# Decoder tail: feed-forward units started inside the last attention batch, PSUM banks of the tail reassigned, ReLU moved to the scalar engine

A Trainium2 kernel in raw Bass, reviewed for correctness before it was run.

## The reference

~~~python
import numpy as np
import jax
import jax.numpy as jnp
def _softmax(x, axis=-1):
    return jax.nn.softmax(x, axis=axis)
def _gelu(x):
    return jax.nn.gelu(x, approximate=True)
def _silu(x):
    return jax.nn.silu(x)
def _sigmoid(x):
    return jax.nn.sigmoid(x)
def _layernorm(x, axis=-1, eps=1e-05):
    m = jnp.mean(x, axis=axis, keepdims=True)
    v = jnp.var(x, axis=axis, keepdims=True)
    return (x - m) / jnp.sqrt(v + eps)
def _scatter_add(tgt, idx, src, axis=0):
    return tgt.at[idx].add(src)
def _segment_sum(src, seg, n):
    return jax.ops.segment_sum(src, seg, n)
kernel_name = 'mk_decoder_postln_d1_seqx_r8_92580d'
def setup_inputs(seed: int=0):
    np.random.seed(seed)
    _w = jnp.asarray
    def _rec_inputs():
        import jax
        import jax.numpy as jnp
        _rk = jax.random.key(seed)
        x = -0.0002928 + 1 * jax.random.normal(jax.random.fold_in(_rk, 1), (32, 56, 128), jnp.float32)
        _lenS = 56 - jax.random.randint(jax.random.fold_in(_rk, 7), (32,), 0, max(1, 56 // 4) + 1, jnp.int32)
        _lenS2 = 1500 - jax.random.randint(jax.random.fold_in(_rk, 8), (32,), 0, max(1, 1500 // 4) + 1, jnp.int32)
        _ctx_1024P = jax.random.normal(jax.random.fold_in(_rk, 11), (32, 16, 128), jnp.float32)
        _ctx_1024c = jax.random.dirichlet(jax.random.fold_in(_rk, 511), 0.3 * jnp.ones((16,), jnp.float32), (32, 1500))
        _ctx_1024t = jnp.einsum('bsk,bkd->bsd', _ctx_1024c, _ctx_1024P)
        _ctx_1024t = _ctx_1024t * jax.lax.rsqrt(jnp.mean(jnp.square(_ctx_1024t)) + 1e-12) * 0.953939
        ctx_1024 = -1.39393e-06 + 0.999914 * (_ctx_1024t + 0.3 * jax.random.normal(jax.random.fold_in(_rk, 611), (32, 1500, 128), jnp.float32))
        return (x, ctx_1024)
    x, ctx_1024 = _rec_inputs()
    def _L0_attn_setup():
        import jax, jax.numpy as jnp
        import numpy as np
        DIM = 128
        HEADS = 16
        HEAD_DIM = DIM // HEADS
        FEAT = 32
        B, N = (4, 512)
        def _elu1(x):
            return jnp.where(x > 0, x + 1.0, jnp.exp(x))
        key = jax.random.key(seed)
        k_x, k_qkv, k_proj, k_wo, k_bo = jax.random.split(key, 5)
        x = jax.random.normal(k_x, (B, N, DIM), dtype=jnp.float32)
        w_qkv = jax.random.normal(k_qkv, (DIM, 3 * DIM), dtype=jnp.float32) * (1.0 / np.sqrt(DIM))
        proj_matrix = jax.random.normal(k_proj, (HEADS, HEAD_DIM, FEAT), dtype=jnp.float32) * (1.0 / np.sqrt(HEAD_DIM))
        w_out = jax.random.normal(k_wo, (DIM, DIM), dtype=jnp.float32) * (1.0 / np.sqrt(DIM))
        b_out = jax.random.normal(k_bo, (DIM,), dtype=jnp.float32) * 0.01
        return {'x': x, 'w_qkv': w_qkv, 'proj_matrix': proj_matrix, 'w_out': w_out, 'b_out': b_out}
    _L0_attn_all = _L0_attn_setup()
    _L0_attn_in = {k: v for k, v in _L0_attn_all.items() if k in ('w_qkv', 'proj_matrix', 'w_out', 'b_out')}
    del _L0_attn_all
    def _L0_xattn_setup():
        import jax, jax.numpy as jnp
        import numpy as np
        import math
        B, S, D, H = (2, 256, 128, 16)
        DK = D // H
        key = jax.random.key(seed)
        ks = jax.random.split(key, 11)
        s = 1.0 / math.sqrt(D)
        return {'q': jax.random.normal(ks[0], (B, S, D), jnp.float32), 'k': jax.random.normal(ks[1], (B, S, D), jnp.float32), 'v': jax.random.normal(ks[2], (B, S, D), jnp.float32), 'Wq': jax.random.normal(ks[3], (D, D), jnp.float32) * s, 'bq': jax.random.normal(ks[4], (D,), jnp.float32) * s, 'Wk': jax.random.normal(ks[5], (D, D), jnp.float32) * s, 'bk': jax.random.normal(ks[6], (D,), jnp.float32) * s, 'Wv': jax.random.normal(ks[7], (D, D), jnp.float32) * s, 'bv': jax.random.normal(ks[8], (D,), jnp.float32) * s, 'Wo': jax.random.normal(ks[9], (D, D), jnp.float32) * s, 'bo': jax.random.normal(ks[10], (D,), jnp.float32) * s}
    _L0_xattn_all = _L0_xattn_setup()
    _L0_xattn_in = {k: v for k, v in _L0_xattn_all.items() if k in ('Wq', 'bq', 'Wk', 'bk', 'Wv', 'bv', 'Wo', 'bo')}
    del _L0_xattn_all
    def _L0_ffn_setup():
        import jax, jax.numpy as jnp
        import numpy as np
        B, S, D_MODEL, D_FF = (4, 256, 128, 512)
        def _quantum_transform(hidden, theta, w_real, w_imag):
            imag = w_imag * jnp.sin(theta + hidden * 0.1)
            quantum_phase = jnp.cos(theta) * w_real + jnp.sin(theta) * w_imag
            return hidden + quantum_phase * imag * 0.1
        key = jax.random.key(seed)
        ks = jax.random.split(key, 8)
        return {'x': jax.random.normal(ks[0], (B, S, D_MODEL), dtype=jnp.float32), 'W1': jax.random.normal(ks[1], (D_MODEL, D_FF), dtype=jnp.float32) * (1.0 / np.sqrt(D_MODEL)), 'b1': jnp.zeros((D_FF,), dtype=jnp.float32), 'quantum_phases': jax.random.normal(ks[2], (D_FF,), dtype=jnp.float32) * (2.0 * np.pi), 'quantum_weights_real': jax.random.normal(ks[3], (D_FF,), dtype=jnp.float32) * 0.1, 'quantum_weights_imag': jax.random.normal(ks[4], (D_FF,), dtype=jnp.float32) * 0.1, 'W2': jax.random.normal(ks[5], (D_FF, D_MODEL), dtype=jnp.float32) * (1.0 / np.sqrt(D_FF)), 'b2': jnp.zeros((D_MODEL,), dtype=jnp.float32)}
    _L0_ffn_all = _L0_ffn_setup()
    _L0_ffn_in = {k: v for k, v in _L0_ffn_all.items() if k in ('W1', 'b1', 'quantum_phases', 'quantum_weights_real', 'quantum_weights_imag', 'W2', 'b2')}
    del _L0_ffn_all
    return {'x': x, 'ctx_1024': ctx_1024, 'L0_attn_w_qkv': _L0_attn_in['w_qkv'], 'L0_attn_proj_matrix': _L0_attn_in['proj_matrix'], 'L0_attn_w_out': _L0_attn_in['w_out'], 'L0_attn_b_out': _L0_attn_in['b_out'], 'L0_xattn_Wq': _L0_xattn_in['Wq'], 'L0_xattn_bq': _L0_xattn_in['bq'], 'L0_xattn_Wk': _L0_xattn_in['Wk'], 'L0_xattn_bk': _L0_xattn_in['bk'], 'L0_xattn_Wv': _L0_xattn_in['Wv'], 'L0_xattn_bv': _L0_xattn_in['bv'], 'L0_xattn_Wo': _L0_xattn_in['Wo'], 'L0_xattn_bo': _L0_xattn_in['bo'], 'L0_ffn_W1': _L0_ffn_in['W1'], 'L0_ffn_b1': _L0_ffn_in['b1'], 'L0_ffn_quantum_phases': _L0_ffn_in['quantum_phases'], 'L0_ffn_quantum_weights_real': _L0_ffn_in['quantum_weights_real'], 'L0_ffn_quantum_weights_imag': _L0_ffn_in['quantum_weights_imag'], 'L0_ffn_W2': _L0_ffn_in['W2'], 'L0_ffn_b2': _L0_ffn_in['b2']}
def reference(x, ctx_1024, L0_attn_w_qkv, L0_attn_proj_matrix, L0_attn_w_out, L0_attn_b_out, L0_xattn_Wq, L0_xattn_bq, L0_xattn_Wk, L0_xattn_bk, L0_xattn_Wv, L0_xattn_bv, L0_xattn_Wo, L0_xattn_bo, L0_ffn_W1, L0_ffn_b1, L0_ffn_quantum_phases, L0_ffn_quantum_weights_real, L0_ffn_quantum_weights_imag, L0_ffn_W2, L0_ffn_b2):
    import jax
    import jax.numpy as jnp
    def _L0_attn_ref(x, w_qkv, proj_matrix, w_out, b_out):
        import jax, jax.numpy as jnp
        import numpy as np
        DIM = 128
        HEADS = 16
        HEAD_DIM = DIM // HEADS
        FEAT = 32
        B, N = (4, 512)
        def _elu1(x):
            return jnp.where(x > 0, x + 1.0, jnp.exp(x))
        b, n, d = x.shape
        h, hd = (HEADS, HEAD_DIM)
        qkv = x @ w_qkv
        q, k, v = jnp.split(qkv, 3, axis=-1)
        to_heads = lambda t: t.reshape(b, n, h, hd).transpose(0, 2, 1, 3)
        q, k, v = (to_heads(q), to_heads(k), to_heads(v))
        q_proj = _elu1(jnp.einsum('bhnd,hdf->bhnf', q, proj_matrix))
        k_proj = _elu1(jnp.einsum('bhnd,hdf->bhnf', k, proj_matrix))
        kv = jnp.einsum('bhnf,bhnd->bhfd', k_proj, v)
        attn = jnp.einsum('bhnf,bhfd->bhnd', q_proj, kv)
        k_sum = k_proj.sum(axis=2)
        z = 1.0 / (jnp.einsum('bhnf,bhf->bhn', q_proj, k_sum) + 1e-08)
        attn = attn * z[..., None]
        out = attn.transpose(0, 2, 1, 3).reshape(b, n, d)
        return out @ w_out + b_out
    def _L0_xattn_ref(q, k, v, Wq, bq, Wk, bk, Wv, bv, Wo, bo):
        import jax, jax.numpy as jnp
        import numpy as np
        import math
        B, S, D, H = (2, 256, 128, 16)
        DK = D // H
        bs = q.shape[0]
        qh = (q @ Wq.T + bq).reshape(bs, -1, H, DK).transpose(0, 2, 1, 3)
        kh = (k @ Wk.T + bk).reshape(bs, -1, H, DK).transpose(0, 2, 1, 3)
        vh = (v @ Wv.T + bv).reshape(bs, -1, H, DK).transpose(0, 2, 1, 3)
        scores = jnp.einsum('bhqd,bhkd->bhqk', qh, kh) / math.sqrt(DK)
        attn = jax.nn.softmax(scores, axis=-1)
        out = jnp.einsum('bhqk,bhkd->bhqd', attn, vh)
        concat = out.transpose(0, 2, 1, 3).reshape(bs, -1, D)
        return concat @ Wo.T + bo
    def _L0_ffn_ref(x, W1, b1, quantum_phases, quantum_weights_real, quantum_weights_imag, W2, b2):
        import jax, jax.numpy as jnp
        import numpy as np
        B, S, D_MODEL, D_FF = (4, 256, 128, 512)
        def _quantum_transform(hidden, theta, w_real, w_imag):
            imag = w_imag * jnp.sin(theta + hidden * 0.1)
            quantum_phase = jnp.cos(theta) * w_real + jnp.sin(theta) * w_imag
            return hidden + quantum_phase * imag * 0.1
        hidden = jnp.einsum('bsd,df->bsf', x, W1) + b1
        q = _quantum_transform(hidden, quantum_phases, quantum_weights_real, quantum_weights_imag)
        act = jax.nn.relu(q)
        return jnp.einsum('bsf,fd->bsd', act, W2) + b2
    x = _layernorm(x + _L0_attn_ref(x, L0_attn_w_qkv, L0_attn_proj_matrix, L0_attn_w_out, L0_attn_b_out), axis=-1)
    x = _layernorm(x + _L0_xattn_ref(x, ctx_1024, ctx_1024, L0_xattn_Wq, L0_xattn_bq, L0_xattn_Wk, L0_xattn_bk, L0_xattn_Wv, L0_xattn_bv, L0_xattn_Wo, L0_xattn_bo), axis=-1)
    x = _layernorm(x + _L0_ffn_ref(x, L0_ffn_W1, L0_ffn_b1, L0_ffn_quantum_phases, L0_ffn_quantum_weights_real, L0_ffn_quantum_weights_imag, L0_ffn_W2, L0_ffn_b2), axis=-1)
    return x
_drawn_inputs = setup_inputs
def setup_inputs(seed=0):
    import zlib
    import numpy as np
    out = dict(_drawn_inputs(seed))
    spreads = {'L0_ffn_b1': (0.0, 0.1), 'L0_ffn_b2': (0.0, 0.1)}
    factors = {'L0_attn_proj_matrix': 3.079,
     'L0_attn_b_out': 6.353,
     'L0_xattn_bq': 3.242,
     'L0_xattn_bk': 64.0,
     'L0_ffn_quantum_phases': 8.0,
     'L0_ffn_quantum_weights_real': 34.796,
     'L0_ffn_quantum_weights_imag': 8.0}
    for name, (base, spread) in spreads.items():
        noise = np.random.default_rng([zlib.crc32(name.encode()), seed]).standard_normal(out[name].shape)
        drawn = base * np.exp(spread * noise) if base else spread * noise
        out[name] = jnp.asarray(drawn.astype(out[name].dtype))
    for name, factor in factors.items():
        out[name] = (out[name] * factor).astype(out[name].dtype)
    return out
~~~

## The kernel before

This version passed the check below.

Parts that the change does not touch are left out, as marked.

~~~python
from contextlib import ExitStack
import numpy as np
import concourse.bass as bass
from concourse import mybir
F32 = mybir.dt.float32
F16 = mybir.dt.float16
ALU = mybir.AluOpType
ACT = mybir.ActivationFunctionType
AX = mybir.AxisListType
P = 128
B, N, D = 32, 56, 128
S = 1500
H, HD = 16, 8
FEAT = 32
FF = 512
SLOT = 64
QUADS = B // 8
QT = 8 * SLOT
G = 4
GC = 4 * N
HQ = H * N
KP = 125
KT = S // KP
KC = 3
CH = S // KC
MB = HQ // P
NM = MB * KC
HALF = P // 2
PAIR = 2 * N
PART = 2 * HD
SHIFT = 64.0
SHIFTS = float(np.full(2, SHIFT, np.float16).view(np.float32)[0])
PBUF = 4
RING = 4
RING_AT = 3
KVW = 33
SCALE = float(HD) ** -0.5
EPS = 1e-5
ROUND = 1.5 * 2.0 ** 23
INV2PI = float(1.0 / (2.0 * np.pi))
TWO_PI_BELOW = 6.283185
# ... lines 42 to 44 left out
PACK = {}
_at = 0
for _name, _w in (("ident", P), ("wqT", P), ("wkT", P), ("wv", P), ("proj", H * FEAT), ("w_out", P),
                  ("WqT", P), ("bq", 1), ("maskKV", 32), ("rows", 3 * P),
                  ("WkT", P), ("WvT", P), ("WoT", P), ("maskQ", 2), ("maskM", H), ("W1", FF), ("W2", FF),
                  ("bk", 1), ("bv", 1), ("b1", 4), ("theta", 4), ("wr", 4), ("wi", 4)):
    PACK[_name] = (_at, _w)
    _at += _w
PACKW = _at
PACK_FIRST = PACK["WkT"][0]
def wait_past(engine, semaphore, count):
    if not isinstance(count, int) or count > 0:
        engine.wait_ge(semaphore, count)
def words(t):
    return t[:, :, :].rearrange("p g n -> p (g n)").bitcast(F32)
def settle(engine, counter):
    engine.nop().then_inc(counter, 1)
STORE_ORDER = (0, 1, 3, 2)
END_SLOT = 3
END_UNITS = {2: "T", 4: "Z", 5: "Y"}
X2T_STEPS = (2, 4, 6)
FBUF = 4
PROJECT_LAG = 5
AHEAD = 2
ROOT_UNIT = 4
EARLY_M = 7
U1_SHIFT = 3
LATE_STACK = 4
PAIR_KINDS = ("T", "Z", "Y")
VW = 48
M_ORDER = ((3, 0), (0, 0), (4, 0), (1, 0), (5, 0), (2, 0), (6, 0), (0, 1), (4, 1), (3, 1), (1, 1), (5, 1),
           (2, 1), (6, 1), (0, 2), (4, 2), (3, 2), (1, 2), (5, 2), (2, 2), (6, 2))
PAIRS = (1, 3, 5, 7, 10, 12, 14, 17, 19)
SHARED = MB // 2
PLAN = ((("M1", "M1", "M1", "K2"), ("M1", "M1"), ()),
        (("M1", "M1", "V"), ("M1", "M1"), ()),
        (("M1", "K2", "M1", "M1"), (), ("M1", "M1")),
        (("K2",), ("T",), ("X",)),
        (("M2", "V", "Z"), ("M2", "M2"), ()),
        (("M2", "M2", "V", "Y"), ("M2", "M2"), ()))
O_COPY = (0, 1)
def unit_plan(u):
# ... lines 87 to 100 left out
    return steps
def active(kind, s1, s2, before):
    return {"K2": s1, "M2": s1, "T": before, "Z": before, "Y": before}.get(kind, s2)
def ring_slots():
    rounds = [[unit for step in unit_plan(u) for part in step for unit in part] for u in range(2)]
    return [{unit: (k + u * U1_SHIFT) % RING for k, unit in enumerate(units)} for u, units in enumerate(rounds)]
def left_in_ring(slots, u, s1, s2, before):
    left = {}
    for (kind, i), slot in slots[u].items():
# ... lines 110 to 112 left out
EARLY = {
# ... lines 114 to 129 left out
EARLY_BANK = early_banks()
def feature_bank(q, u):
    return 2 + u % (2 if q in EARLY else 4)
def build(nc, ctx_dram, x_dram, pack_dram, out_dram):
    with ExitStack() as stack:
        pack = stack.enter_context(nc.sbuf_tensor("pack", [P, PACKW], F32))
# ... lines 136 to 145 left out
        for name, shape in (("b2_all", [P, P]), ("x_all", [P, QUADS, 4 * D]),
                            ("u_bias", [P, 4]), ("s_coef", [P, 4])):
            shared[name] = stack.enter_context(nc.sbuf_tensor(name, shape, F32))
        psum = stack.enter_context(nc.psum_tensor("psum", [P, 8, 512], F32))
# ... lines 150 to 167 left out
def decoder_block(nc, ctx_dram, x_dram, pack_dram, out_dram, m):
# ... lines 169 to 173 left out
    with ExitStack() as stack:
        def sb(name, shape, dt=F32):
            return stack.enter_context(nc.sbuf_tensor(name, shape, dt))
        def sem(name):
            return stack.enter_context(nc.semaphore(name))
# ... lines 179 to 225 left out
        q_dram = nc.dram_tensor("q_halves", (2, P, B * SLOT), F16, kind="Internal").ap()
        k_dram = nc.dram_tensor("k_halves", (2, 2, P, S), F16, kind="Internal").ap()
# ... lines 228 to 257 left out
        INIT = 2 + 4
# ... lines 259 to 263 left out
        sine, z = (t[:, :, :].rearrange("p g n -> p (g n)").bitcast(F32)[:, 0:FBUF * QT].rearrange(
            "p (f n) -> p f n", f=FBUF) for t in k_stack)
        stats_f, mv_f = sb("stats_f", [P, 4 * QUADS, 6]), sb("mv_f", [P, 2, 4 * QUADS, 2])
        std_f, rstd_f = sb("std_f", [P, 2, 4 * QUADS]), sb("rstd_f", [P, 2, 4 * QUADS])
        ln_stats_done, ln_var, ln_std, ln_rstd = ([sem(f"ln{k}_{what}") for k in (2, 3)]
                                                  for what in ("stats", "var", "std", "rstd"))
        x2_done, x2T_ps, x2T_sb, x2b_done, h_ps = (sem("x2_done"), sem("x2T_ps"), sem("x2T_sb"), sem("x2b_done"),
                                                   sem("h_ps"))
        turns_ready, whole_ready, frac_ready, sine_ready = (sem("turns_ready"), sem("whole_ready"),
                                                            sem("frac_ready"), sem("sine_ready"))
        z_ready, hid_ready, f_ps, y_done, out_ready, stored = (sem("z_ready"), sem("hid_ready"), sem("f_ps"),
                                                               sem("y_done"), sem("out_ready"), sem("stored"))
        UNITS = QUADS * G
        LAST = QUADS - 1
        W1, W2 = w("W1"), w("W2").rearrange("p (g n) -> p g n", g=G)
        out_view = out_dram.rearrange("(q p e) n d -> q e n p d", q=QUADS, e=2)
        X2T_BANK, F_BANKS = banks[5], (banks[4], banks[7])
        scores = banks[0:RING_AT]
        ring = banks[RING_AT:RING_AT + RING]
        O = banks[7]
        PER = {"K1": KC, "K2": KC, "V": KC, "M1": NM, "M2": NM, "X": 1, "T": 1, "Z": 1, "Y": 1}
        DONE = {"K1": k32_done, "K2": k32_done, "V": v_done, "M1": mx_done, "M2": mx_done, "X": m_ready, "T": o_ready, "Z": oT_done,
                "Y": y_added}
        with nc.Block() as block:
            @block.sync
            def _(sp):
                sp.dma_start(pack[:, 0:PACK_FIRST], pack_dram[:, 0:PACK_FIRST]).then_inc(pack_first, 16)
                sp.wait_ge(x_zeroed, 1)
                for e in range(2):
                    sp.dma_start(x_pairs[SLOT * e:SLOT * e + N, 0:4, :], x_view[e, :, 0:4, :]
                                 ).then_inc(x_first, 16)
                sp.dma_start(pack[:, PACK_FIRST:], pack_dram[:, PACK_FIRST:]).then_inc(pack_rest, 16)
# ... lines 296 to 344 left out
                def place_m(n, u):
# ... lines 346 to 349 left out
                    for half in range(2):
# ... lines 351 to 353 left out
                        sp.dma_start(q_diag[u][row:row + 1, at:at + 3 * P].rearrange("o (r c) -> o r c", c=P),
                                     mT[whole, :]).then_inc(m_placed, 16)
                        at = 3 * P * (1 - half)
                        sp.dma_start(q_diag[u][row:row + 1, at:at + HALF], mT[3:4, part]).then_inc(m_placed, 16)
# ... lines 358 to 367 left out
                stack_q(2)
                def body(b, u, s2, s1, load4):
                    if s2:
                        load_k(b + 1, 1 - u)
# ... lines 372 to 395 left out
            def _(pool):
                pool.memset(x_all[:, :, :], 0.0).then_inc(x_zeroed, 1)
                for t, value in ((ones, 1.0), (minus_half, -0.5), (eps_z, 1e-8)):
                    pool.memset(t[:], value).then_inc(consts, 1)
# ... lines 400 to 411 left out
                def add_b_out(q):
# ... lines 413 to 417 left out
                    nc.gpsimd.tensor_tensor(
                        xres[:, :].rearrange("p (a d) -> p a d", a=4), x_quad(q).rearrange("p (a d) -> p a d", a=4),
                        b_all[:, :].rearrange("p (o d) -> p o d", o=1).to_broadcast([P, 4, D]),
                        ALU.add).then_inc(xres_ready, 1)
                def root(q):
                    pool.wait_ge(ln1_var, q + 1)
                    settle(pool, pool_settled)
                    nc.gpsimd.tensor_scalar(std[:, :], mv[:, :, 1], EPS, None, ALU.add).then_inc(ln1_std, 1)
                    pool.wait_ge(ln1_std, q + 1)
                    nc.gpsimd.tensor_tensor(rstd[:, :], std[:, :], minus_half[:, 0:4], ALU.pow).then_inc(ln1_rstd, 1)
# ... lines 428 to 434 left out
                def keep_x1(q):
# ... lines 436 to 438 left out
                    nc.gpsimd.tensor_tensor(
                        x_quad(q).rearrange("p (a d) -> p a d", a=4), x1[:, :].rearrange("p (a d) -> p a d", a=4),
                        c_all[:, :].rearrange("p (o d) -> p o d", o=1).to_broadcast([P, 4, D]),
                        ALU.add).then_inc(x1_kept, 1)
                def split(n, buf, half, i):
                    if i == 0:
# ... lines 445 to 468 left out
                def diag_q(n, u):
# ... lines 470 to 473 left out
                    nc.gpsimd.tensor_tensor(
                        q_diag[u][:, :].rearrange("p (g h n) -> p g h n", g=G, h=2),
                        q.to_broadcast([P, G, 2, N]),
                        w("maskQ").rearrange("p (o h e) -> p o h e", o=1, e=1).to_broadcast([P, G, 2, N]),
                        ALU.mult).then_inc(qd_ready, 1)
                def max_q(n, u):
                    if not isinstance(n, int) or n > 1:
# ... lines 481 to 483 left out
                    nc.gpsimd.tensor_tensor(
                        q_max[u][:, :].rearrange("p (h n) -> p h n", h=H), q.to_broadcast([P, H, N]),
                        w("maskM").rearrange("p (h o) -> p h o", o=1).to_broadcast([P, H, N]),
                        ALU.mult).then_inc(qm_ready, 1)
                copy_x(0)
                pool.wait_ge(pack_rest, 16)
                pool.wait_ge(consts, 1)
                nc.gpsimd.tensor_scalar(bv_all[:, :], ones[:, :], w("bv"), None, ALU.mult).then_inc(bv_ready, 1)
                add_b_out(0)
                for i in range(KC):
# ... lines 494 to 526 left out
                keep_x1(QUADS - 1)
                def body(b, pair, u, s1, s2, fresh=False):
                    if s1 and not fresh:
                        split(b + 2, u, pair + 1, 0)
# ... lines 531 to 555 left out
                def add_b2(q):
                    pool.wait_ge(x2T_ps, q + 1)
                    xs = x_all[:, q, :].rearrange("p (a d) -> p a d", a=4)
                    nc.gpsimd.tensor_tensor(xs, xs, b2_all[:, :].rearrange("p (o d) -> p o d", o=1
                                                                           ).to_broadcast([P, 4, D]),
                                            ALU.add).then_inc(x2b_done, 1)
                root_f(0, 0, 4 * LAST, 1)
                for q in range(LAST):
                    add_b2(q)
                for k in range(UNITS):
                    pool.wait_ge(whole_ready, k + 1)
                    nc.gpsimd.tensor_tensor(turns[:, k % FBUF, :], turns[:, k % FBUF, :], whole[:, k % FBUF, :],
                                            ALU.subtract).then_inc(frac_ready, 1)
                    if k == ROOT_UNIT:
                        root_f(0, 4 * LAST, 4 * QUADS, 2)
# ... lines 571 to 574 left out
            def _(act):
                for i, dst in enumerate((wqp, wkp)):
                    act.wait_ge(fold_ps, i + 1)
                    nc.scalar.copy(dst[:, :], banks[2 + i]).then_inc(fold_sb, 1)
                act.wait_ge(consts, 3)
                act.wait_ge(v_ones, 2)
                def x_T(q):
                    act.wait_ge(xT_ps, q + 1)
                    nc.scalar.copy(xT[:, :], banks[0]).then_inc(xT_sb, 1)
                def front(q, back, ahead):
                    act.wait_ge(v_ps, q + 1)
                    for e in range(2):
                        rows = slice(SLOT * e, SLOT * e + SLOT)
                        nc.scalar.copy(v_s[rows, :, e, 0:32], banks[0][rows, :].rearrange("p (a c) -> p a c", c=32)
                                       ).then_inc(v_sb, 1)
                    for u in range(8):
                        act.wait_ge(feat_ps, q * 8 + u + 1)
                        wait_past(act, feat_done, q * 8 + u - 3)
                        bank = banks[feature_bank(q, u)]
                        nc.scalar.activation(e_buf[:, u % 4, :], bank, ACT.Exp)
# ... lines 595 to 603 left out
                def denominators(q):
                    act.wait_ge(at_ps, q + 1)
                    nc.scalar.activation(den[:, :], banks[7], ACT.Identity, bias=eps_z[:, 0:1]).then_inc(den_done, 1)
                def x1_T(q):
                    act.wait_ge(x1T_ps, q + 1)
                    nc.scalar.copy(x1T[:, :], banks[1]).then_inc(x1T_sb, 1)
                def q_hi(q):
                    act.wait_ge(q_ps, q + 1)
                    nc.scalar.activation(qh[:, bass.ds(q * QT, QT)], banks[1], ACT.Identity,
                                         bias=w("bq")).then_inc(qh_done, 1)
                def exp(b, t):
                    for half in range(2):
                        k = 2 * t + half
                        act.wait_ge(s_ready, b * 2 * KT + k + 1)
                        if half == 0:
                            wait_past(act, pv_done, b * KT + t - PBUF + 1)
                        nc.scalar.activation(probs[0:KP, t % PBUF, half * 2 * GC:(half + 1) * 2 * GC],
                                             scores[k % RING_AT][0:KP, 0:2 * GC], ACT.Exp, scale=SCALE).then_inc(p_ready, 1)
                def v_copy(n, i, u, bank):
                    act.wait_ge(ready["V"], n * 3 + i + 1)
                    if i == 0:
                        wait_past(act, pv_done, (n - 1) * KT)
                    at = 4 * i * G * VW + 8
                    to = v_ext[u][0:KP, at:at + 4 * G * VW].rearrange("p (x a c) -> p x a c", a=2, c=VW // 2)
                    nc.scalar.copy(to[:, :, :, 0:2 * HD],
                                   bank[0:KP, :].rearrange("p (x a c) -> p x a c", a=2, c=2 * HD)).then_inc(v_done, 1)
                def m_copy(n, bank):
                    act.wait_ge(ready["X"], n + 1)
                    wait_past(act, m_placed, n * 64)
                    nc.scalar.copy(mT[:, :], bank.bitcast(F16)[0:MB, 0:P]).then_inc(m_ready, 1)
                def k_copy(n, i, bank):
                    act.wait_ge(ready["K"], n * KC + i + 1)
                    wait_past(act, kl_done, (n - 1) * KC + i + 1)
                    nc.scalar.activation(k32[:, i * CH:(i + 1) * CH], bank[:, 0:CH], ACT.Identity,
                                         bias=w("bk")).then_inc(k32_done, 1)
                def early_copies(units):
                    for kind, n, i in units:
# ... lines 641 to 649 left out
                front(1, True, True)
                act.wait_ge(init, INIT)
                front(2, True, True)
                front(QUADS - 1, True, False)
# ... lines 654 to 657 left out
                early_copies(EARLY["keys"])
                act.wait_ge(turns_in, 1)
                nc.scalar.activation(ang[:, 3:5, :], ang[:, 1:3, :], ACT.Sin, scale=TWO_PI_BELOW).then_inc(sin_done, 1)
                x1_T(QUADS - 1)
                q_hi(QUADS - 1)
                def body(b, u, s1, s2):
                    def copies(units):
                        for kind, i in units:
# ... lines 666 to 668 left out
                            if kind == "X" and s2:
                                m_copy(b + 1, bank)
                            if kind == "K1" and s2:
                                k_copy(b + 1, i, bank)
                            if kind == "K2" and s1:
                                k_copy(b + 2, i, bank)
                    for m, (one, two, three) in enumerate(plans[u]):
                        exp(b, 2 * m)
                        if not s2 and 2 * m in X2T_STEPS:
                            x2_T(X2T_STEPS.index(2 * m))
                        copies(one)
                        exp(b, 2 * m + 1)
                        copies(two + three)
                def x2_T(q):
                    act.wait_ge(x2T_ps, q + 1)
                    nc.scalar.copy(x2T[:, q, :], X2T_BANK).then_inc(x2T_sb, 1)
                for b in range(2):
                    body(b, b % 2, True, True)
                with act.Fori(1, B // 2 - 1) as i:
                    for u in range(2):
                        body(i * 2 + u, u, True, True)
                body(B - 2, 0, False, True)
                body(B - 1, 1, False, False)
                def turn(k):
                    act.wait_ge(h_ps, k + 1)
                    nc.scalar.activation(turns[:, k % FBUF, :], banks[k % G], ACT.Identity,
                                         bias=u_bias[:, k % G:k % G + 1], scale=0.1 * INV2PI).then_inc(turns_ready, 1)
                for k in range(AHEAD):
                    turn(k)
                for k in range(UNITS):
                    act.wait_ge(frac_ready, k + 1)
                    wait_past(act, z_ready, k - FBUF + 1)
                    nc.scalar.activation(sine[:, k % FBUF, :], turns[:, k % FBUF, :], ACT.Sin,
                                         scale=TWO_PI_BELOW).then_inc(sine_ready, 1)
                    if k + AHEAD < UNITS:
                        turn(k + AHEAD)
                    if k == ROOT_UNIT + 2:
                        x2_T(LAST)
            @block.tensor
            def _(pe):
                pe.wait_ge(pack_first, 16)
                for i, name in enumerate(("wqT", "wkT")):
                    nc.tensor.matmul(banks[2 + i], w(name), w("proj"), start=True, stop=True).then_inc(fold_ps, 1)
                pe.wait_ge(consts, 3)
                nc.tensor.matmul(banks[4][:, 0:P], ones[0:1, :], m["b_out_row"], start=True, stop=True)
                nc.tensor.matmul(banks[4][:, P:2 * P], ones[0:1, :], m["b2_row"], start=True,
                                 stop=True).then_inc(row_ps, 1)
                pe.wait_ge(fold_sb, 2)
                pe.wait_ge(row_done, 2)
                def x_T(q):
                    pe.wait_ge(xq_ready, q + 1)
                    for p in range(4):
                        last = nc.tensor.transpose(banks[0][:, p * P:(p + 1) * P], xq[:, p * D:(p + 1) * D], ident)
                    last.then_inc(xT_ps, 1)
                def values(q):
# ... lines 724 to 774 left out
                def queries(q):
                    pe.wait_ge(x1T_sb, q + 1)
                    nc.tensor.matmul(banks[1], w("WqT"), x1T[:, :], start=True, stop=True).then_inc(q_ps, 1)
                def release(before):
                    if before is not None:
                        held, j, k = before
                        pe.wait_ge(DONE[held], k * PER[held] + j + 1)
                def unit(kind, i, n, u, bank, before):
                    release(before)
                    if kind in ("K1", "K2"):
# ... lines 785 to 916 left out
                def body(b, pair, u, s1, s2, before, held):
                    held = dict(held)
                    def go(units):
                        for kind, i in units:
                            if active(kind, s1, s2, before):
                                n, slot = of_batch(kind, b, pair), slots[u][kind, i]
                                if kind in ("M1", "M2") and i in PAIRS:
                                    release(held[slots[u][kind, i + 1]])
                                unit(kind, i, n, u if kind in ("K2", "M2") else 1 - u, ring[slot], held[slot])
                                held[slot] = (kind, i, n)
                    for m, (one, two, three) in enumerate(plans[u]):
                        score(b, 2 * m, u)
                        if not s2 and 2 * m in X2T_STEPS:
                            x2_T(X2T_STEPS.index(2 * m))
                        go(one)
                        score(b, 2 * m + 1, u)
                        go(two)
                        if m:
                            pv(b, 2 * m - 2, u)
                            pv(b, 2 * m - 1, u)
                        elif before:
                            pv(b - 1, KT - 2, 1 - u)
                            pv(b - 1, KT - 1, 1 - u)
                        go(three)
                    if not s2:
                        pv(b, KT - 2, u)
                        pv(b, KT - 1, u)
                def held_by(b, pair, u, s1, s2, before):
                    left = left_in_ring(slots, u, s1, s2, before)
                    return {slot: (kind, i, of_batch(kind, b, pair)) for slot, (kind, i) in left.items()}
                def x2_T(q):
                    pe.wait_ge(x2_done, q + 1)
                    wait_past(pe, x2T_sb, q)
                    for p in range(4):
                        last = nc.tensor.transpose(X2T_BANK[:, p * P:(p + 1) * P], x_all[:, q, p * D:(p + 1) * D],
                                                   ident)
                    last.then_inc(x2T_ps, 1)
                def hidden(k):
                    q, g = divmod(k, G)
                    if g == 0:
                        pe.wait_ge(x2T_sb, q + 1)
                    wait_past(pe, z_ready, k - G + 1)
                    nc.tensor.matmul(banks[g], W1[:, g * P:(g + 1) * P], x2T[:, q, :], start=True,
                                     stop=True).then_inc(h_ps, 1)
                def project(k):
                    q, g = divmod(k, G)
                    pe.wait_ge(hid_ready, k + 1)
                    if g == 0:
                        wait_past(pe, y_done, q - 1)
                    for p in range(4):
                        last = nc.tensor.matmul(F_BANKS[q % 2][:, p * P:(p + 1) * P],
                                                hid[q % 2][:, g, p * P:(p + 1) * P], W2[:, g, :],
                                                start=(g == 0 and p == 0), stop=(g == G - 1), skip_group_check=True)
                    if g == G - 1:
                        last.then_inc(f_ps, 1)
                pe.wait_ge(ql_done, QUADS)
                pe.wait_ge(o_zeroed, 1)
                body(0, 0, 0, True, True, False, {s: held[RING_AT + s] for s in range(RING)})
                body(1, 0, 1, True, True, True, held_by(0, 0, 0, True, True, False))
                with pe.Fori(1, B // 2 - 1) as i:
                    body(i * 2, i, 0, True, True, True, held_by(i * 2 - 1, i - 1, 1, True, True, True))
                    body(i * 2 + 1, i, 1, True, True, True, held_by(i * 2, i, 0, True, True, True))
                last = B // 2 - 1
                body(B - 2, last, 0, False, True, True, held_by(B - 3, last - 1, 1, True, True, True))
                body(B - 1, last, 1, False, False, True, held_by(B - 2, last, 0, False, True, True))
                pe.wait_ge(p_ready, B * 2 * KT)
                for k in range(UNITS + PROJECT_LAG):
                    if k in END_UNITS:
                        unit(END_UNITS[k], 0, B // 2 - 1, 0, ring[END_SLOT], None)
                    if k == ROOT_UNIT + 5:
                        x2_T(LAST)
                    if k < UNITS:
                        hidden(k)
                    if k >= PROJECT_LAG:
                        project(k - PROJECT_LAG)
            @block.vector
            def _(dve):
                dve.memset(v_s[:, :, :, :], 0.0).then_inc(v_zeros, 1)
                dve.wait_ge(v_zeros, 1)
                for e in range(2):
                    dve.memset(v_s[SLOT * e:SLOT * e + N, :, e, 32:33], 1.0).then_inc(v_ones, 1)
                dve.memset(words(k_stack[0]), SHIFTS).then_inc(init, 1)
                dve.wait_ge(row_ps, 1)
                dve.tensor_copy(b_all[:, :], banks[4][:, 0:P]).then_inc(row_done, 1)
                dve.tensor_copy(b2_all[:, :], banks[4][:, P:2 * P]).then_inc(row_done, 1)
                dve.memset(words(k_stack[1]), SHIFTS).then_inc(init, 1)
                dve.memset(c_hl[:, :, :, S:S + 4], 0.0).then_inc(c_zeroed, 1)
                dve.wait_ge(c_row_ps, 1)
                dve.tensor_copy(c_all[:, :], banks[1][:, 0:P]).then_inc(c_row, 1)
                def feature(q, u):
# ... lines 1007 to 1012 left out
                    dve.scalar_tensor_tensor(dst, e_buf[:, u % 4, :], 1.0, relu_buf[:, u % 4, :], ALU.min,
                                             ALU.add).then_inc(feat_done, 1)
                def residual(q):
                    dve.wait_ge(yo_ps, q + 1)
                    dve.wait_ge(xres_ready, q + 1)
                    dve.tensor_tensor(xr[:, :], banks[1], xres[:, :], ALU.add).then_inc(xr_done, 1)
                    dve.wait_ge(xr_done, q + 1)
                    ln_stats(dve, xr, stats, mv, (ln1_stats, ln1_var, dve_settled), q)
# ... lines 1021 to 1023 left out
                def key_values(q, i):
# ... lines 1025 to 1029 left out
                    dve.tensor_tensor(kvd[:, i, :, :, :], src[:, :, :, 32:33].to_broadcast([P, 2, 8, 32]), mask_kv,
                                      ALU.mult).then_inc(kv_sb, 1)
                def q_lo(q):
                    dve.wait_ge(qh_done, q + 1)
                    dve.scalar_tensor_tensor(ql[:, bass.ds(q * QT, QT)], banks[1], w("bq"),
                                             qh[:, bass.ds(q * QT, QT)], ALU.add, ALU.subtract).then_inc(ql_done, 1)
                def attend(q):
                    dve.wait_ge(den_done, q + 1)
                    dve.reciprocal(rden[:, :], den[:, :]).then_inc(rden_done, 1)
                    dve.wait_ge(rden_done, q + 1)
                    dve.tensor_tensor(aT[:, :], banks[6], rden[:, :], ALU.mult).then_inc(aT_done, 1)
                def early_maxima(units):
                    for kind, n, i in units:
# ... lines 1043 to 1067 left out
                for name, hi in (("WkT", WkH), ("WvT", WvH)):
                    dve.tensor_copy(hi[:, :], w(name)).then_inc(split_hi, 1)
                dve.tensor_copy(ident16[:, :], ident).then_inc(init, 1)
                dve.wait_ge(split_hi, 2)
                for name, hi, lo in (("WkT", WkH, WkL), ("WvT", WvH, WvL)):
# ... lines 1073 to 1092 left out
                def m_max(n, i, bank):
# ... lines 1094 to 1097 left out
                    dve.tensor_reduce(mx[:, r * KC + c:r * KC + c + 1], bank[:, 0:CH], AX.X,
                                      ALU.max).then_inc(mx_done, 1)
                def m_row(n):
                    dve.wait_ge(mx_done, (n + 1) * NM)
                    dve.tensor_reduce(mrow[:, :], mx[:, :].rearrange("p (r c) -> p r c", c=KC), AX.X,
                                      ALU.max).then_inc(m_fold, 1)
                    dve.wait_ge(m_fold, n + 1)
                    wait_past(dve, ready["X"], n)
                    dve.tensor_scalar(m16[:, 0:MB], mrow[:, :], -1.0 / SHIFT, None, ALU.mult).then_inc(m_cast, 1)
                def normalise_o(pair, bank):
                    dve.wait_ge(ready["T"], pair + 1)
                    sums = bank.rearrange("p (s j c) -> p s j c", s=4, j=G)
# ... lines 1110 to 1118 left out
                    last.then_inc(o_ready, 1)
                def turn_o(pair, bank):
                    dve.wait_ge(ready["Z"], pair + 1)
                    dve.tensor_copy(oT[:, :], bank[:, 0:P]).then_inc(oT_done, 1)
                def add_y(pair, bank):
                    dve.wait_ge(ready["Y"], pair + 1)
                    xs = x_pairs[:, bass.ds(pair, 1), :].rearrange("p o d -> p (o d)")
                    dve.tensor_tensor(xs, bank[:, 0:D], xs, ALU.add).then_inc(y_added, 1)
                def o_copy(b, u):
                    dve.wait_ge(pv_done, b * KT + KT)
# ... lines 1129 to 1167 left out
                early = range(4 * LAST)
                def body(b, pair, u, s1, s2, before):
                    def reduce(units):
                        for kind, i in units:
                            bank = ring[slots[u][kind, i]]
                            if kind == "M1" and s2:
                                m_max(b + 1, i, bank)
                                if i == NM - 1:
                                    m_row(b + 1)
                                    if not s1:
                                        dve.wait_ge(y_added, 4 * LAST)
                                        stats_of(0, early)
                                        variances(0, early, 1)
# ... lines 1181 to 1184 left out
                            if kind == "Z" and before:
                                turn_o(pair - 1, bank)
                            if kind == "Y" and before:
                                add_y(pair - 1, bank)
                    for m, parts in enumerate(plans[u]):
                        if (m, -1) == O_COPY and before and s2:
                            o_copy(b - 1, 1 - u)
                        for part, units in enumerate(parts):
                            reduce(units)
                            if (m, part) == O_COPY and before and s2:
                                o_copy(b - 1, 1 - u)
                for b in range(2):
                    body(b, 0, b, True, True, b > 0)
                with dve.Fori(1, B // 2 - 1) as i:
                    for u in range(2):
                        body(i * 2 + u, i, u, True, True, True)
                body(B - 2, B // 2 - 1, 0, False, True, True)
                o_copy(B - 2, 0)
                invert_std(0, early, 1)
                for q in range(LAST):
                    normalised(0, q).then_inc(x2_done, 1)
                body(B - 1, B // 2 - 1, 1, False, False, True)
                def rounded(k):
                    dve.wait_ge(turns_ready, k + 1)
                    wait_past(dve, frac_ready, k - FBUF + 1)
                    dve.tensor_scalar(whole[:, k % FBUF, :], turns[:, k % FBUF, :], ROUND, -ROUND, ALU.add,
                                      ALU.add).then_inc(whole_ready, 1)
                def modulated(k):
                    dve.wait_ge(sine_ready, k + 1)
                    dve.scalar_tensor_tensor(z[:, k % FBUF, :], sine[:, k % FBUF, :], s_coef[:, k % G:k % G + 1],
                                             banks[k % G], ALU.mult, ALU.add).then_inc(z_ready, 1)
                def relu(k):
                    dve.wait_ge(z_ready, k + 1)
                    if k % G == 0:
                        wait_past(dve, f_ps, k // G - 1)
                    dve.tensor_scalar(hid[k // G % 2][:, k % G, :], z[:, k % FBUF, :], w("b1")[:, k % G:k % G + 1], 0.0,
                                      ALU.add, ALU.max).then_inc(hid_ready, 1)
                def sum3(q):
                    dve.wait_ge(f_ps, q + 1)
                    dve.wait_ge(x2b_done, q + 1)
                    dve.tensor_tensor(x_all[:, q, :], F_BANKS[q % 2], x_all[:, q, :], ALU.add).then_inc(y_done, 1)
                    dve.wait_ge(y_done, q + 1)
                    pairs = range(4 * q, 4 * q + 4)
                    stats_of(1, pairs)
                    variances(1, pairs, q + 1)
                last_pair, last_quad = B // 2 - 1, range(4 * LAST, 4 * QUADS)
                o_copy(B - 1, 1)
                for k in range(AHEAD):
                    rounded(k)
                normalise_o(last_pair, ring[END_SLOT])
                for k in range(UNITS):
                    modulated(k)
                    if k + AHEAD < UNITS:
                        rounded(k + AHEAD)
                    relu(k)
                    if k == 0:
                        turn_o(last_pair, ring[END_SLOT])
                    if k == 1:
                        add_y(last_pair, ring[END_SLOT])
                    if k == 2:
                        dve.wait_ge(y_added, last_pair + 1)
                        stats_of(0, last_quad)
                        variances(0, last_quad, 2)
                    if k == ROOT_UNIT:
                        invert_std(0, last_quad, 2)
                        normalised(0, LAST).then_inc(x2_done, 1)
                    if k >= G + 2 and k % G == 2:
                        sum3(k // G - 1)
                invert_std(1, early, 1)
                normalised(1, 0).then_inc(out_ready, 1)
                sum3(LAST)
                normalised(1, 1).then_inc(out_ready, 1)
                invert_std(1, last_quad, 2)
                normalised(1, LAST).then_inc(out_ready, 1)
                normalised(1, 2).then_inc(out_ready, 1)
def pack_inputs(i):
# ... lines 1261 to 1287 left out
def kernel(**inputs):
# ... lines 1289 to 1293 left out
    drams = [nc.dram_tensor(name, a.shape, F32, kind="ExternalInput").ap() for name, a in arrays.items()]
    out = nc.dram_tensor("out", (B, N, D), F32, kind="ExternalOutput").ap()
# ... lines 1296 to 1298 left out
~~~

## The change

The change overlaps the start of the feed-forward stage with the last attention batch. The first four hidden matmuls go into the four ring banks, which no ring unit uses in that batch, and the vector engine computes their turns and roundings before attention ends. The projection, the last transpose and the last pair's output units move to the former score and O banks. ReLU moves from the vector engine to the scalar engine, and the look-ahead grows from two units to three.

~~~diff
--- before.py
+++ after.py
@@ -59,14 +59,15 @@
     return t[:, :, :].rearrange("p g n -> p (g n)").bitcast(F32)
 def settle(engine, counter):
     engine.nop().then_inc(counter, 1)
 STORE_ORDER = (0, 1, 3, 2)
-END_SLOT = 3
 END_UNITS = {2: "T", 4: "Z", 5: "Y"}
 X2T_STEPS = (2, 4, 6)
 FBUF = 4
 PROJECT_LAG = 5
-AHEAD = 2
+AHEAD = 3
+PREPARED = 4
+PREPARED_AT = {6: (0, 1), 8: (2,), 10: (3,)}
 ROOT_UNIT = 4
 EARLY_M = 7
 U1_SHIFT = 3
 LATE_STACK = 4
@@ -276,9 +277,9 @@
         UNITS = QUADS * G
         LAST = QUADS - 1
         W1, W2 = w("W1"), w("W2").rearrange("p (g n) -> p g n", g=G)
         out_view = out_dram.rearrange("(q p e) n d -> q e n p d", q=QUADS, e=2)
-        X2T_BANK, F_BANKS = banks[5], (banks[4], banks[7])
+        X2T_BANKS, F_BANKS, END_BANK = (banks[5], banks[2]), (banks[0], banks[1]), banks[7]
         scores = banks[0:RING_AT]
         ring = banks[RING_AT:RING_AT + RING]
         O = banks[7]
         PER = {"K1": KC, "K2": KC, "V": KC, "M1": NM, "M2": NM, "X": 1, "T": 1, "Z": 1, "Y": 1}
@@ -680,9 +681,9 @@
                         exp(b, 2 * m + 1)
                         copies(two + three)
                 def x2_T(q):
                     act.wait_ge(x2T_ps, q + 1)
-                    nc.scalar.copy(x2T[:, q, :], X2T_BANK).then_inc(x2T_sb, 1)
+                    nc.scalar.copy(x2T[:, q, :], X2T_BANKS[q // LAST]).then_inc(x2T_sb, 1)
                 for b in range(2):
                     body(b, b % 2, True, True)
                 with act.Fori(1, B // 2 - 1) as i:
                     for u in range(2):
@@ -690,21 +691,28 @@
                 body(B - 2, 0, False, True)
                 body(B - 1, 1, False, False)
                 def turn(k):
                     act.wait_ge(h_ps, k + 1)
-                    nc.scalar.activation(turns[:, k % FBUF, :], banks[k % G], ACT.Identity,
+                    nc.scalar.activation(turns[:, k % FBUF, :], banks[3 + k % G], ACT.Identity,
                                          bias=u_bias[:, k % G:k % G + 1], scale=0.1 * INV2PI).then_inc(turns_ready, 1)
-                for k in range(AHEAD):
-                    turn(k)
+                def relu(k):
+                    act.wait_ge(z_ready, k + 1)
+                    if k % G == 0:
+                        wait_past(act, f_ps, k // G - 1)
+                    nc.scalar.activation(hid[k // G % 2][:, k % G, :], z[:, k % FBUF, :], ACT.Relu,
+                                         bias=w("b1")[:, k % G:k % G + 1]).then_inc(hid_ready, 1)
                 for k in range(UNITS):
                     act.wait_ge(frac_ready, k + 1)
                     wait_past(act, z_ready, k - FBUF + 1)
                     nc.scalar.activation(sine[:, k % FBUF, :], turns[:, k % FBUF, :], ACT.Sin,
                                          scale=TWO_PI_BELOW).then_inc(sine_ready, 1)
-                    if k + AHEAD < UNITS:
+                    if PREPARED <= k + AHEAD < UNITS:
                         turn(k + AHEAD)
+                    if k:
+                        relu(k - 1)
                     if k == ROOT_UNIT + 2:
                         x2_T(LAST)
+                relu(UNITS - 1)
             @block.tensor
             def _(pe):
                 pe.wait_ge(pack_first, 16)
                 for i, name in enumerate(("wqT", "wkT")):
@@ -928,8 +936,11 @@
                         score(b, 2 * m, u)
                         if not s2 and 2 * m in X2T_STEPS:
                             x2_T(X2T_STEPS.index(2 * m))
                         go(one)
+                        if not s2 and 2 * m in PREPARED_AT:
+                            for k in PREPARED_AT[2 * m]:
+                                hidden(k)
                         score(b, 2 * m + 1, u)
                         go(two)
                         if m:
                             pv(b, 2 * m - 2, u)
@@ -947,17 +958,17 @@
                 def x2_T(q):
                     pe.wait_ge(x2_done, q + 1)
                     wait_past(pe, x2T_sb, q)
                     for p in range(4):
-                        last = nc.tensor.transpose(X2T_BANK[:, p * P:(p + 1) * P], x_all[:, q, p * D:(p + 1) * D],
-                                                   ident)
+                        last = nc.tensor.transpose(X2T_BANKS[q // LAST][:, p * P:(p + 1) * P],
+                                                   x_all[:, q, p * D:(p + 1) * D], ident)
                     last.then_inc(x2T_ps, 1)
                 def hidden(k):
                     q, g = divmod(k, G)
                     if g == 0:
                         pe.wait_ge(x2T_sb, q + 1)
                     wait_past(pe, z_ready, k - G + 1)
-                    nc.tensor.matmul(banks[g], W1[:, g * P:(g + 1) * P], x2T[:, q, :], start=True,
+                    nc.tensor.matmul(banks[3 + g], W1[:, g * P:(g + 1) * P], x2T[:, q, :], start=True,
                                      stop=True).then_inc(h_ps, 1)
                 def project(k):
                     q, g = divmod(k, G)
                     pe.wait_ge(hid_ready, k + 1)
@@ -981,12 +992,12 @@
                 body(B - 1, last, 1, False, False, True, held_by(B - 2, last, 0, False, True, True))
                 pe.wait_ge(p_ready, B * 2 * KT)
                 for k in range(UNITS + PROJECT_LAG):
                     if k in END_UNITS:
-                        unit(END_UNITS[k], 0, B // 2 - 1, 0, ring[END_SLOT], None)
+                        unit(END_UNITS[k], 0, B // 2 - 1, 0, END_BANK, None)
                     if k == ROOT_UNIT + 5:
                         x2_T(LAST)
-                    if k < UNITS:
+                    if PREPARED <= k < UNITS:
                         hidden(k)
                     if k >= PROJECT_LAG:
                         project(k - PROJECT_LAG)
             @block.vector
@@ -1197,51 +1208,50 @@
                     body(b, 0, b, True, True, b > 0)
                 with dve.Fori(1, B // 2 - 1) as i:
                     for u in range(2):
                         body(i * 2 + u, i, u, True, True, True)
+                def rounded(k):
+                    dve.wait_ge(turns_ready, k + 1)
+                    wait_past(dve, frac_ready, k - FBUF + 1)
+                    dve.tensor_scalar(whole[:, k % FBUF, :], turns[:, k % FBUF, :], ROUND, -ROUND, ALU.add,
+                                      ALU.add).then_inc(whole_ready, 1)
+                def first_turn(k):
+                    dve.wait_ge(h_ps, k + 1)
+                    dve.tensor_scalar(turns[:, k, :], banks[3 + k % G], 0.1 * INV2PI, u_bias[:, k % G:k % G + 1],
+                                      ALU.mult, ALU.add).then_inc(turns_ready, 1)
                 body(B - 2, B // 2 - 1, 0, False, True, True)
                 o_copy(B - 2, 0)
                 invert_std(0, early, 1)
                 for q in range(LAST):
                     normalised(0, q).then_inc(x2_done, 1)
                 body(B - 1, B // 2 - 1, 1, False, False, True)
-                def rounded(k):
-                    dve.wait_ge(turns_ready, k + 1)
-                    wait_past(dve, frac_ready, k - FBUF + 1)
-                    dve.tensor_scalar(whole[:, k % FBUF, :], turns[:, k % FBUF, :], ROUND, -ROUND, ALU.add,
-                                      ALU.add).then_inc(whole_ready, 1)
                 def modulated(k):
                     dve.wait_ge(sine_ready, k + 1)
+                    wait_past(dve, hid_ready, k - FBUF + 1)
                     dve.scalar_tensor_tensor(z[:, k % FBUF, :], sine[:, k % FBUF, :], s_coef[:, k % G:k % G + 1],
-                                             banks[k % G], ALU.mult, ALU.add).then_inc(z_ready, 1)
-                def relu(k):
-                    dve.wait_ge(z_ready, k + 1)
-                    if k % G == 0:
-                        wait_past(dve, f_ps, k // G - 1)
-                    dve.tensor_scalar(hid[k // G % 2][:, k % G, :], z[:, k % FBUF, :], w("b1")[:, k % G:k % G + 1], 0.0,
-                                      ALU.add, ALU.max).then_inc(hid_ready, 1)
+                                             banks[3 + k % G], ALU.mult, ALU.add).then_inc(z_ready, 1)
                 def sum3(q):
                     dve.wait_ge(f_ps, q + 1)
                     dve.wait_ge(x2b_done, q + 1)
                     dve.tensor_tensor(x_all[:, q, :], F_BANKS[q % 2], x_all[:, q, :], ALU.add).then_inc(y_done, 1)
                     dve.wait_ge(y_done, q + 1)
                     pairs = range(4 * q, 4 * q + 4)
                     stats_of(1, pairs)
                     variances(1, pairs, q + 1)
+                for k in range(PREPARED):
+                    first_turn(k)
+                    rounded(k)
                 last_pair, last_quad = B // 2 - 1, range(4 * LAST, 4 * QUADS)
                 o_copy(B - 1, 1)
-                for k in range(AHEAD):
-                    rounded(k)
-                normalise_o(last_pair, ring[END_SLOT])
+                normalise_o(last_pair, END_BANK)
                 for k in range(UNITS):
                     modulated(k)
-                    if k + AHEAD < UNITS:
+                    if PREPARED <= k + AHEAD < UNITS:
                         rounded(k + AHEAD)
-                    relu(k)
                     if k == 0:
-                        turn_o(last_pair, ring[END_SLOT])
+                        turn_o(last_pair, END_BANK)
                     if k == 1:
-                        add_y(last_pair, ring[END_SLOT])
+                        add_y(last_pair, END_BANK)
                     if k == 2:
                         dve.wait_ge(y_added, last_pair + 1)
                         stats_of(0, last_quad)
                         variances(0, last_quad, 2)
~~~

## The check

The check is the build for the chip, then a run in the instruction-level simulator with its race detector on. The run must end, and the outputs must be finite and agree with the reference within bounds. The ways it can end:

A. it passes
B. a data race: two accesses to the same memory (SBUF, PSUM or DRAM) that nothing orders, a PSUM bank conflict among them
C. a semaphore race: a wait that different increments can meet, or an increment or clear that is not ordered with a wait and can change what the wait sees
D. deadlock or hang: instructions wait on each other for ever, whether the build finds the cycle, the simulator stops, or the run times out
E. NaN or inf turns up in an output or on the way
F. wrong values: finite, but they differ from the reference by more than the check allows
G. a read of memory that was never written or still holds another tile's data, or an access out of bounds
H. the build refuses the kernel: no space, an operand or instruction that the hardware rules do not allow, or a check of the builder such as low-precision accumulation
I. the chip stops the program with an error

## The review, before the run

**Ring banks 3–6, now written by `hidden(0..3)` inside `body(B - 1)`.** With `s1` and `s2` false, only T, Z and Y could be active there. They serve `pair - 1` and must belong to u = 0 alone, since `body(1, 0, 1, True, True, True)` would otherwise ask for pair -1.

The last readers of ring units in these banks are in `body(B - 2)`. The vector engine raises `x2_done` after that body. The scalar engine copies `x2_T(0)` after its own `body(B - 2)`. `hidden(0)` waits `x2T_sb` ≥ 1, which covers both.

**Bank 5, the place that deserves the least trust.** `x2_T(2)` fills bank 5 at step 6. `hidden(2)` overwrites it at step 8 with no wait on `x2T_sb` ≥ 3.
- `score(b, 8)` comes first and covers halves 16 and 17.
- Half 17 reuses the score bank of half 14, so it needs `p_ready` ≥ 24b + 15.
- The scalar engine runs `exp(b, 6)` (halves 12, 13), then `x2_T(2)`, then half 14.
- The copy is therefore finished before `hidden(2)`. The order is transitive but real; the body of `score` is not shown.

**Bank 7 (O, now `END_BANK`).** T reads the SBUF copy of O, so it must wait for `o_copy(B - 1, 1)`, which is also the last read of O. Z needs `o_ready` and Y needs `oT_done`, so T, Z and Y serialise as they did in ring slot 3. What remains is an accumulation group that `pv` might leave open.

**Banks 0, 1, 2.** `pe.wait_ge(p_ready, B * 2 * KT)` precedes all projections and `x2_T(LAST)`. `q // LAST` gives 0, 0, 0, 1. F bank reuse keeps its `y_done` wait.

**Hidden bank reuse.** `hidden(k)` waits `z_ready` ≥ k - 3, so `modulated(k - 4)` has read the bank. The turn that read it came earlier in the same chain.

**SBUF rings of four.**
- turns: `turn(k + 3)` overwrites slot k - 1 and waits `h_ps` ≥ k + 4, hence `z_ready` ≥ k, hence `sine(k - 1)` is done.
- whole: `rounded(k)` waits `frac_ready` ≥ k - 3.
- sine: waits `z_ready` ≥ k - 3.
- z: its reader is now the scalar engine, and `modulated` gained `wait_past(dve, hid_ready, k - FBUF + 1)`.
- hid: `relu` keeps the `f_ps` wait, so quad q - 2 is projected before reuse.

**Aliases.** z lies in `k_stack[1]`, which the last batch reads. `modulated(0)` follows `o_copy(B - 1, 1)`, hence all `pv` and scores. sine lies in `k_stack[0]`, and its first write follows every exp. The storage of `turns` and `whole` is not shown, and they are now written before attention ends. An alias to a live attention buffer would be a race. At 8 KiB each they do not obviously fit one.

**Counts.** Turns 0–3 come from `first_turn` and 4–15 from the scalar loop at k = 1..12. Roundings split the same way. Hidden is 0–3, then 4–15. ReLU is 0–14 in the loop, then 15.

`turns_ready` now has two incrementing engines. The scalar engine's first increment needs `h_ps` ≥ 5, hence `z_ready` ≥ 1, hence all four vector increments. The order is total.

**Deadlock.**
- `first_turn(3)` needs only `hidden(3)` at step 10, and the tensor engine needs nothing further from the vector engine to reach it.
- At scalar k = 6, `turn(9)` needs `hidden(9)`, which sits behind `x2_T(LAST)`. That needs `x2_done` = 4 from vector k = 4, whose root needs Pool unit 4 and the variances of vector k = 2. No cycle.
- `sum3(0)` at vector k = 6 needs `project(3)`: `hid_ready` ≥ 4 from scalar k = 4, and `hidden(8)` with `z_ready` ≥ 5.
- `sum3(1)` at k = 10 needs `relu(7)` at scalar k = 8, and `x2T_sb` = 4 from scalar k = 6. Satisfied.

**Operands and numerics.** `tensor_scalar` with an immediate and a `[P, 1]` pointer follows the Trainium skill's VectorE page on scalar operands. Multiply then add costs one extra rounding against the scalar engine's fused form, which is harmless before range reduction. ReLU with bias equals add then max; the ScalarE page lists relu as filler in every table set. `u_bias` is ordered before `first_turn` through `x2_done` and `h_ps`.

Chances: A 82%, B 7%, C 2%, D 3%, E 1%, F 2%, G 1%, H 2%, I 0%.
Forecast: A.

## The result

The version passed the check. It also gave the right result on a Trainium2 chip.

## Which parts matter

Each of these was run through the same check:

- the change without its part at lines 694 to 707 (from `nc.scalar.activation(turns[:, k % FBUF, :], banks[k % G], ACT.Identity`) of the kernel before: failed with a data race ("RaceCondition: Single-core race (core 0) / WRITE(e_buf) without proper synchronization with prior op WRITE(e_buf) which is Pool instruction #486, but this WRITE is only synchronized with Pool instructions through #482. / Prior Instruction I-900 :  PL TensorTensor wait:S[whole_ready]>=1 out=[dt.float32@e_buf_set:[[2048, 128], [1, 512]]] in=[dt.float32@e_buf_set:[[2048, 128], [1, 512]], dt.float32@c_in_set:[[3000, 128], [1, 512]]] op=AluOpType.subtract  update:S[frac_ready]++1")

## Why

**Who produces `turns`: the one place a run decides.** `first_turn(k)` on the vector engine now produces units 0–3. The scalar engine produces 4–15 through `if PREPARED <= k + AHEAD < UNITS:`, which is k = 1 to 12. Unit 4 reuses slot 0. At k = 1 the scalar engine first waits `frac_ready` ≥ 2, so Pool's subtract of unit 0 in that slot is done.

The run without the hunk at lines 694–707 keeps the scalar prelude, which with `AHEAD = 3` issues `turn(0)` to `turn(2)`. `turn(0)` waits only for `h_ps` ≥ 1 and writes the slot that `first_turn(0)` filled. Pool may already be subtracting there. The tool reports this kind of fault: a "WRITE(e_buf)" not ordered after the Pool TensorTensor that waits `S[whole_ready]>=1`.

The message does not name the later writer. The code leaves `turn(0)` as the fit, since `first_turn(0)` precedes `rounded(0)` in vector order and `turn(4)` is covered by `frac_ready` ≥ 2. The other faults of that variant (old banks, no ReLU on any engine) were not reported.

**Where `turns` and `whole` live.** The same message shows the subtract's output in `e_buf_set` and its second input in `c_in_set`. So `turns` shares the storage of the feature buffer, whose printed uses end with the front. `whole` shares the storage of `c_in`, by its name the context input. The full version writes both before attention ends, and no race was reported.

**Bank 5.** `x2_T(2)` fills it at step 6 and `hidden(2)` overwrites it at step 8. `hidden(2)` has no wait of its own on that copy, because `g` is 2 and `z_ready` would be compared with -1. The order runs through the scores. `score(b, 8)` reuses the bank of half 14, whose exp stands after the `x2_T(2)` copy in scalar order. The body of `score` is not shown, but the detector accepted the result. Listing unit 2 under step 6 in `PREPARED_AT` would remove that order (not run).

**Two engines on `turns_ready`.** The scalar engine's first increment needs `h_ps` ≥ 5. `hidden(4)` needs `z_ready` ≥ 1, and `modulated(0)` follows all four `first_turn` calls. No wait can be met by a different mix of increments.

**ReLU on the scalar engine.** In scalar trip k, `turn(k + 3)` stands before `relu(k - 1)`. On the tensor engine, `hidden(k + 3)` stands after `project(k - 3)`, which needs `relu(k - 3)` from scalar trip k - 2. That has already run, so there is no cycle. With `PROJECT_LAG = 3` the tensor engine would wait in `project(0)` for `relu(0)` before reaching `hidden(4)`. The scalar engine would wait in `turn(4)` for `hidden(4)` before reaching `relu(0)`. That would hang (not run); by the same count a lag of 4 is the least that avoids this cycle (also not run).

**z ring.** Its reader moved off the writing engine. The new `wait_past(dve, hid_ready, k - FBUF + 1)` makes `relu(k - 4)` finish before `modulated(k)` reuses the slot. The order already stands without it: `modulated(k)` waits for `sine(k)`, which comes after `relu(k - 4)` in scalar order, so dropping the wait should open no race (not run).

**Bank split in the tail.** Hidden uses 3–6, projection 0 and 1, the last transpose 2, and the last output units 7. Banks 0–2 are freed by `pe.wait_ge(p_ready, B * 2 * KT)`. Bank 7 is freed by `o_copy(B - 1, 1)`, provided unit T waits for it; that code is not shown.

**Not settled.** The one partial run tests the scalar hunk as a whole. It does not show separately that the z wait, the bank 2 choice or the step numbers are needed.

## On a chip

A simulator pass alone leaves open how the chip times accesses to one PSUM bank; the Trainium skill's PSUM page says two engines colliding in one bank and quadrant raise an error and can return wrong data. Here the version also gave the right result on a Trainium2 chip, so what stays open is whether other timings could differ; nothing shown points to that.

## The review in hindsight

The forecast was right. Two steps carried it. The first is the trace of bank 5 through `score(b, 8)`, the exp of half 14 and the `x2_T(2)` copy. The second is the counting that gave turns 0–3 to the vector engine and 4–15 to the scalar engine, with the total order on `turns_ready`. The partial run breaks that split, along with the other parts of its hunk.

One argument was weak: "At 8 KiB each they do not obviously fit one." Size did not rule out an alias. The tool message places `turns` in `e_buf_set` and `whole` in `c_in_set`, whose rows of 2048 and 3000 words have room. What must make the early writes safe, since the detector accepted them, is that those buffers' earlier uses are ordered before them, not that the tiles are too large. The review could not see the allocations, and it did name the alias as a possible race.

The deadlock section checked chosen trips but did not work out the general loop of `turn(k + 3)`, `relu(k - 1)` and `project`, where the margin in `PROJECT_LAG` is one unit.

## What to carry to other kernels

When the first trips of a pipeline move to another engine, check that the old producer gave those trips up. In the partial run the old scalar producer was left in place and the detector stopped on two unordered writes to one slot. Check too what else the early-written buffers share storage with, since the tool message showed both tiles living in buffers of earlier stages.
